# A change to a kernel

A Trainium2 kernel in raw Bass. Each change is traced through the code before it is run; then its result is given, and at the end why.

## The inputs

From the reference program:

~~~python
kernel_name = 'mk_gnn_preln_d2_gnn_r8_3f8e70'
~~~

The reference program's inputs, by name, type and shape:

~~~text
x: float32 [12500, 64]
src: int32 [212500]
dst: int32 [212500]
edge_attr_64: float32 [212500, 64]
L0_gnn_Wl: float32 [3, 64, 64]
L0_gnn_Wr: float32 [3, 64, 64]
L0_gnn_b: float32 [3, 64]
L1_gnn_W0: float32 [128, 64]
L1_gnn_b0: float32 [64]
L1_gnn_W1: float32 [64, 64]
L1_gnn_b1: float32 [64]
L1_gnn_W2: float32 [64, 64]
L1_gnn_b2: float32 [64]
~~~

## The kernel

This version passes the check below. Parts that the changes do not touch are left out, as marked.

~~~python
from contextlib import ExitStack
import concourse.bass as bass
from concourse import mybir
F32 = mybir.dt.float32
F16 = mybir.dt.float16
BF16 = mybir.dt.bfloat16
F8 = mybir.dt.float8e4
F8E5 = mybir.dt.float8e5
I32 = mybir.dt.int32
U8 = mybir.dt.uint8
U16 = mybir.dt.uint16
ALU = mybir.AluOpType
ACT = mybir.ActivationFunctionType
AX = mybir.AxisListType
N = 12500
E = 212500
D = 64
LAYERS = 3
EPS = 1e-5
GP = 125
GT = N // GP
GE = E // GP
P = 128
LO = 125
HI = N // LO
G = 5
NB = 26
DB = 375
BLOCK = DB + LO
SUBS = BLOCK // LO
SKEW = 3
DENSE = NB * DB
TILES_D = DENSE // LO
TILES_S = HI - TILES_D
NG = N // G
NT = NG // LO
DG = DB // G
HI2 = HI // 2
HALF = HI2 * G
COLS = HALF + G
NO_COL = 510
WORDS = HI2 * DB
# ... lines 43 to 47 left out
W = TRI * PER_GROUP
C_WORDS = 63
L_WORDS = 32
ONE_E5 = 0x3C
BYTE_STEP = 0x20
PS_SLOTS = 2
ROW = 425
ROWS = E // ROW
ROW_SLOTS = 13
HEADS = 4
# ... lines 58 to 63 stand in the diff
MAX_H = 60000.0
CHUNKS = 5
CHUNK = HI // CHUNKS
CHUNK_WORDS = WORDS // CHUNKS
SR = 17
NS = E // (LO * SR)
SPAN = 152
S_WORDS = SPAN // 4
SE_WORDS = N + SPAN
GC = TILES_S + 1
FIRST_S = NS - GC
SP_FIRST = DENSE - 2 * LO
SP_COLS = N - SP_FIRST + SPAN
# ... lines 77 to 82 left out
assert HEADS * LO * ROW == E and NO_COL % G == 0 and NT * LO * G == N and PARTS[-1][1] * LO >= NB * DG
assert all(h % CHUNK != CHUNK - 1 and h < HI - 1 for h in PACED)
assert LO * SR * NS == E and TILES_S == NB - 1 - SKEW and ROW * ROWS == E
def dense_path(nc, x, src, dst, attr, Wl, Wr, b, W0, b0, W1, b1, W2, b2, out, verdict, used, kept):
    with ExitStack() as ctx:
        def sb(name, shape, dt=F32, stack=ctx):
            return stack.enter_context(nc.sbuf_tensor(name, shape, dt))
        def pb(name, shape, dt=F32, stack=ctx):
            return stack.enter_context(nc.psum_tensor(name, shape, dt))
        def sem(name, stack=ctx):
            used.append(stack.enter_context(nc.semaphore(name)))
            return used[-1]
        def pool_dma_sem(name):
            return kept.enter_context(nc.semaphore(name))
        matrix = nc.dram_tensor("matrix", (NB, P, WORDS), U16).ap()
# ... lines 98 to 103 stand in the diff
        low = sb("low", [P, NG], F16)
        col = sb("col", [P, NG], F16)
        rel_word = sb("rel_word", [LO, NS * SR], U16)
        rel_value = sb("rel_value", [LO, NS * SR], BF16)
        base_i = sb("base_i", [1, NS], I32)
        base_sp = sb("base_sp", [1, GC], I32)
        gidx = sb("gidx", [P, GC * SR], I32)
        ident = sb("ident", [P, P])
        wl = sb("wl", [P, LAYERS, D])
        wr = sb("wr", [D + 1, LAYERS, D])
        w0a = sb("w0a", [P, D])
        w0v = sb("w0v", [D, D])
        w1 = sb("w1", [D, D])
        w2 = sb("w2", [D, D])
        b01 = sb("b01", [D, 2])
        b2_bc = sb("b2_bc", [LO, D])
        flags = sb("flags", [P, 4])
        ps_build = [pb(f"ps_build{i}", [P, 2, 512]) for i in range(PS_SLOTS)]
        ps_S = [pb(f"ps_S{i}", [P, 512]) for i in range(2)]
# ... lines 123 to 128 stand in the diff
        with ExitStack() as part:
            def psb(name, shape, dt=F32):
# ... lines 131 to 137 stand in the diff
            lim = lim_all[0:LO, :]
            ones = psb("ones", [1, P])
# ... lines 140 to 145 stand in the diff
            row_i = psb("row_i", [LO, NT], I32)
            begin_f = psb("begin_f", [LO, NT])
            begin_i = psb("begin_i", [LO, NT], I32)
            rows_all = psb("rows", [P, ROW_SLOTS, ROW], I32)
            rows = rows_all[0:LO, :, :]
# ... lines 151 to 157 stand in the diff
            off_T = lim_all[:, :].bitcast(BF16)
# ... lines 159 to 166 stand in the diff
                :, EQ_SLOTS * NG // 2:EQ_SLOTS * NG // 2 + HT_SLOTS // 2 * BLOCK].rearrange("p (s c) -> p s c", c=BLOCK)
            hT_sb = [a[:, k, :] for a in (hT_own, hT_more) for k in range(HT_SLOTS // 2)]
            prep_sems = []
            def ps(name):
                prep_sems.append(sem("p_" + name, part))
                return prep_sems[-1]
            ld_x, ld_heads, ld_w = ps("ld_x"), ps("ld_heads"), ps("ld_w")
            heads_f_ok, under_ok, heads_ps, row_ok, begin_ok, c_ok = (
# ... lines 175 to 193 stand in the diff
            @block.sync
# ... lines 195 to 216 stand in the diff
                for t in range(NB):
# ... lines 218 to 232 stand in the diff
            @block.gpsimd
            def _(pool):
                nc.gpsimd.iota(lim, pattern=[[G, NG]], base=0, channel_multiplier=0).then_inc(limits_ok, 1)
# ... lines 236 to 241 stand in the diff
                nc.gpsimd.memset(ident[:, :], 0.0).then_inc(pool_step, 1)
                nc.gpsimd.memset(flags[:, :], 0.0).then_inc(constants, 1)
# ... lines 244 to 341 stand in the diff
                def step(ins):
                    count[0] += 1
                    ins.then_inc(dve_step, 1)
                    dve.wait_ge(dve_step, count[0])
# ... lines 346 to 410 stand in the diff
                                        turn[:, 0, 0:LATE_TURNS].unsqueeze(2).broadcast_to((1, LATE_TURNS, LATE)), ALU.is_lt).then_inc(dve_step, 1)
                nc.vector.tensor_scalar(below[0:1, nl:nl + FIRST_S], base_f[:, 0:FIRST_S], float(DENSE - SPAN), None, ALU.is_gt).then_inc(dve_step, 1)
                nc.vector.tensor_tensor(below[0:1, nl + FIRST_S:nl + NS], base_f[:, FIRST_S:NS], turn[:, 1, 0:GC], ALU.is_lt).then_inc(dve_step, 1)
                nc.vector.tensor_scalar(base_f[:, FIRST_S:NS], base_f[:, FIRST_S:NS], -float(SP_FIRST), 0.0, ALU.add, ALU.max).then_inc(dve_step, 1)
                count[0] += 4
                dve.wait_ge(dve_step, count[0])
# ... lines 417 to 453 stand in the diff
        def counts(a, q):
            row = a[0:LO, (q // 2) * DB:(q // 2 + 1) * DB].bitcast(F8)
            return row.rearrange("p (w b) -> p w b", b=2)[:, :, q % 2]
        def tile_of(q):
            return q // 2 + HI2 * (q % 2)
        rcb = sb("rcb", [P, BLOCK])
        hT_in = sb("hT_in", [D + 1, BLOCK])
        h_rows = sb("h_rows", [LO, SUBS, D])
        scaled = sb("scaled", [P, BLOCK])
        hT_out = hT_in[0:D, :]
        halves = sb("halves", [LO, SUBS, 2 * D], F16)
        big = sb("big", [LO, SUBS, D])
        top = sb("top", [LO, 2])
        S_sp = sb("S_sp", [P, SP_COLS])
        ramp_s = sb("ramp_s", [LO, SR, S_WORDS], U16)
        here_s = sb("here_s", [LO, SR, S_WORDS], U16)
        onehot_s = sb("onehot_s", [P, 3, SR, S_WORDS], I32)
        chunk_in = [[sem(f"chunk_in{l}_{c}") for c in range(CHUNKS)] for l in range(1, LAYERS)]
        def load_chunk(sp, l, t, c):
            at = slice(c * CHUNK_WORDS, (c + 1) * CHUNK_WORDS)
            sp.dma_start(A0[:, at], matrix[bass.ds(t, 1), :, at].rearrange("o p c -> (o p) c")).then_inc(chunk_in[l - 1][c], 16)
        def hold(eng, turns, sem_, value, *more):
# ... lines 476 to 503 left out
        def gather_pool(pool, nd, l, G2, pace):
            nc.gpsimd.memset(S_sp[:, :], 0.0).then_inc(nd.gzero, 1)
            for g in range(GC):
                if g >= 2:
                    pool.wait_ge(nd.gsummed, g - 1)
                for r in range(SR):
                    if r >= 1:
                        pool.wait_ge(*pace(g, r))
                    nc.gpsimd.indirect_dma_start(
                        out=G2[g % 2][:, 2 * D * r:2 * D * (r + 1)], out_offset=None, in_=h_tab[l][:, :],
                        in_offset=bass.IndirectOffsetOnAxis(ap=gidx[:, SR * g + r:SR * g + r + 1], axis=0)).then_inc(nd.gath[g % 2], 16)
# ... lines 515 to 626 left out
        with ExitStack() as part:
# ... lines 628 to 639 left out
            byte_of, word_i, shift, base, value = (
# ... lines 641 to 679 left out
            def _(sp):
                def body(m, par):
                    i = m * 2 + par
                    if does(i, 1):
                        hold(sp, sp_turns, act_evacuated, i * (UNITS - BATCHES))
                        hold(sp, sp_turns, dve_evacuated, i * BATCHES)
                        for c in range(CHUNKS):
                            at = slice(c * CHUNK_WORDS, (c + 1) * CHUNK_WORDS)
                            sp.dma_start(matrix[bass.ds(i - 1, 1), :, at].rearrange("o p c -> (o p) c"),
                                         A[1 - par][:, at]).then_inc(a_stored[1 - par], 16)
# ... lines 690 to 692 left out
                        node_sp_store(sp, nd, 0, i - 2)
                    if does(i, 1):
                        node_sp_load_turned(sp, nd, 0, i - 1)
                    if fixed(i) and i == NB:
                        sp.wait_ge(a_stored[0], 16 * CHUNKS * (NB // 2))
# ... lines 698 to 703 stand in the diff
            @block.gpsimd
            def _(pool):
                nc.gpsimd.iota(ramp[:, :, :], pattern=[[0, W], [1, C_WORDS]], base=0, channel_multiplier=0).then_inc(ramp_ok, 1)
# ... lines 707 to 712 stand in the diff
            @block.tensor
            def _(pe):
                pe.wait_ge(ramp_ok, 5)
                def body(m, par):
                    i = m * 2 + par
# ... lines 718 to 749 left out
            def _(act):
# ... lines 751 to 768 left out
            def _(dve):
# ... lines 770 to 773 left out
                    def step(ins, k):
                        ins.then_inc(code_step, 1)
                        dve.wait_ge(code_step, i * 8 + k)
# ... lines 777 to 842 left out
        SE = A1S[:, :]
# ... lines 844 to 1229 left out
def general_path(nc, x, src, dst, attr, Wl, Wr, b, W0, b0, W1, b1, W2, b2, out):
    with ExitStack() as ctx:
        def sb(name, shape, dt=F32):
            return ctx.enter_context(nc.sbuf_tensor("g_" + name, shape, dt))
        def pb(name, shape, dt=F32):
            return ctx.enter_context(nc.psum_tensor("g_" + name, shape, dt))
        def sem(name):
            return ctx.enter_context(nc.semaphore("g_" + name))
# ... lines 1238 to 1240 left out
        X = sb("X", [GP, GT, D])
        H = sb("H", [GP, GT, D])
        S = sb("S", [GP, GT, D + 1])
        rcnt = sb("rcnt", [GP, GT])
        stat = sb("stat", [GP, 2, GT])
        src_i = sb("src_i", [GP, GE], I32)
        dst_i = sb("dst_i", [GP, GE], I32)
        ident = sb("ident", [GP, GP])
        earlier = sb("earlier", [GP, GP])
# ... lines 1250 to 1264 left out
        w1 = sb("w1", [D, D])
        w2 = sb("w2", [D, D])
        bias = sb("bias", [GP, LAYERS + 1, D])
# ... lines 1268 to 1391 left out
                        def step(ins, k):
                            ins.then_inc(dve_step, 1)
                            dve.wait_ge(dve_step, 6 * j + k)
# ... lines 1395 to 1461 left out
                        def step(ins, k):
                            ins.then_inc(dve_step, 1)
                            dve.wait_ge(dve_step, 3 * t + 2 + k)
# ... lines 1465 to 1538 left out
~~~

## The check

Each version is built for the chip and then run in the instruction-level simulator with its race detector on. The run must end, and the outputs must be finite and agree with the reference within bounds. A version can fail by a data race, a semaphore race, a deadlock, NaN or inf, wrong values, a read of memory that it has not written, or a refusal by the build. The simulator fills memory that was never written with NaN and refuses most reads of bytes that still belong to an earlier tile.

## Change 1, to the kernel above

~~~diff
--- before.py
+++ after.py
@@ -58,6 +58,13 @@
 EQ_SLOTS = 3
 HT_SLOTS = 6
 PARTS = ((0, 8), (8, 12), (12, 16))
+LANDS = ((0, 8), (8, 16), (16, 20))
+BEGINS = ((0, 10), (10, 16), (16, 20))
+HEAD_PARTS = ((0, 8), (8, 20))
+TURNED = (13, 20)
+FLAT = E // LO
+VALUE_BITS = 0x4270
+VALUE_STEP = 10
 COUNT_MAX = 15.5
 A_SCALE = 512.0
 LOW_SCALE = 2048.0
@@ -98,6 +105,7 @@
         h_T = [nc.dram_tensor(f"h_T{i}", (D, NB * BLOCK), F32).ap() for i in range(LAYERS)]
         rcnt_d = nc.dram_tensor("rcnt_d", (1, NB * BLOCK), F32).ap()
         rcnt_n = nc.dram_tensor("rcnt_n", (1, N), F32).ap()
+        packed = nc.dram_tensor("packed", (E,), I32).ap()
         h_tab = [nc.dram_tensor(f"h_tab{i}", (N, 2 * D), F16).ap() for i in range(LAYERS)]
         H_all = [sb(f"H{i}", [P, HI, 2 * D], F16) for i in range(2)]
         H = [h[0:LO, :, :] for h in H_all]
@@ -123,6 +131,7 @@
         ps_mix = pb("ps_mix", [P, 512])
         ps_turn = pb("ps_turn", [P, 512])
         constants = sem("constants")
+        tab_stored, cnt_stored = sem("tab_stored"), sem("cnt_stored")
         sp_turns, act_turns, pe_turns, pool_turns = sem("sp_turns"), sem("act_turns"), sem("pe_turns"), sem("pool_turns")
         def by_tile(a):
             return a.rearrange("(h p) d -> p h d", p=LO)
@@ -131,7 +140,7 @@
                 return sb("p_" + name, shape, dt, part)
             X = psb("X", [LO, HI, D])
             Y = psb("Y", [LO, HI, D])
-            stat = psb("stat", [LO, 3, HI])
+            bias_c = psb("bias_c", [P, 4])
             heads_i = psb("heads_i", [LO, HEADS], I32)
             heads_f = psb("heads_f", [LO, HEADS])
             lim_all = psb("lim", [P, NG], U16)
@@ -140,6 +149,7 @@
             ones_h = psb("ones_h", [P, 1], BF16)
             limit_i = psb("limit_i", [LO, NT], I32)
             limit = psb("limit", [LO, NT])
+            limit_no = psb("limit_no", [LO, NT])
             turn_i = psb("turn_i", [1, 2, NB], I32)
             turn = psb("turn", [1, 2, NB])
             row_f = psb("row_f", [LO, NT])
@@ -151,7 +161,12 @@
             below = psb("below", [LO, 512])
             work = psb("work", [P, 3, NT, P])
             ws_f, off, hi_f = (work[0:LO, k, :, :] for k in range(3))
-            ws, wd = ws_f.bitcast(I32), off.bitcast(I32)
+            window = ws_f.bitcast(I32)
+            halfwords = window.rearrange("p t e -> p (t e)").bitcast(U16).rearrange("p (t e k) -> p t e k", t=NT, k=2)
+            w_src, w_dst = halfwords[:, :, :, 0], halfwords[:, :, :, 1]
+            staged = H_all[1][0:LO, :, :].rearrange("p h d -> p (h d)").bitcast(I32)
+            src_c, dst_c, pair = (staged[:, FLAT * k:FLAT * (k + 1)] for k in range(3))
+            pair_halves = pair.bitcast(U16).rearrange("p (c k) -> p c k", k=2)
             under = [work[0:LO, k, :, :].rearrange("p t e -> p (t e)").bitcast(BF16)[:, q * NG:(q + 1) * NG]
                      for k in (0, 2) for q in range(2)]
             ok = X[:, 0:2 * NT, :].rearrange("p h d -> p (h d)").rearrange("p (t e) -> p t e", t=NT)
@@ -159,8 +174,9 @@
             equal = rows_all[:, :, :].rearrange("p s c -> p (s c)").bitcast(BF16)[:, 0:EQ_SLOTS * NG].rearrange(
                 "p (s c) -> p s c", s=EQ_SLOTS)
             rel_i = psb("rel_i", [LO, NS, SR], I32)
+            rel_n = rel_i[:, :, :].rearrange("p s r -> p (s r)")
+            rel_half = rel_n.bitcast(U16).rearrange("p (c k) -> p c k", k=2)[:, :, 0]
             base_f = psb("base_f", [1, NS])
-            Y2 = X[:, :, :].rearrange("p h d -> p (h d)")
             cnt = psb("cnt", [LO, NT, G])
             hT_own = psb("hT_own", [D, HT_SLOTS // 2, BLOCK])
             hT_more = rows_all[0:D, :, :].rearrange("p s c -> p (s c)").bitcast(F32)[
@@ -175,19 +191,23 @@
                 ps("heads_f_ok"), ps("under_ok"), ps("heads_ps"), ps("row_ok"), ps("begin_ok"), ps("c_ok"))
             row_in = [pool_dma_sem(f"p_row_in{i}") for i in range(ROW_SLOTS)]
             row_used, limits_ok = ps("row_used"), ps("limits_ok")
-            dst_in, src_in = pool_dma_sem("p_dst_in"), [pool_dma_sem(f"p_src_in{i}") for i in range(len(PARTS))]
-            idx_turned, idx_copied, dve_step, act_step = ps("idx_turned"), ps("idx_copied"), ps("dve_step"), ps("act_step")
+            pk_in = [pool_dma_sem(f"p_pk_in{i}") for i in range(len(LANDS))]
+            ld_dst, ld_src, paired, pk_stored = ps("ld_dst"), ps("ld_src"), ps("paired"), ps("pk_stored")
+            idx_turned, idx_copied, dve_step = ps("idx_turned"), ps("idx_copied"), ps("dve_step")
             varied, rooted, normed, h_turned, h_copied = (
                 ps("varied"), ps("rooted"), ps("normed"), ps("h_turned"), ps("h_copied"))
             h_stored = [ps(f"h_stored{i}") for i in range(HT_SLOTS)]
-            squared, centred, cnt_ok, cnt_stored, pool_step, halved = (
-                ps("squared"), ps("centred"), ps("cnt_ok"), ps("cnt_stored"), ps("pool_step"), ps("halved"))
+            squared, centred, cnt_ok, pool_step, halved = (
+                ps("squared"), ps("centred"), ps("cnt_ok"), ps("pool_step"), ps("halved"))
+            tiles_ok, apart, biases = ps("tiles_ok"), ps("apart"), ps("biases")
             off_ok, off_turned, off_copied, equal_ok, counted_ok = (
                 ps("off_ok"), ps("off_turned"), ps("off_copied"), ps("equal_ok"), ps("counted_ok"))
             ld_gidx, gidx_zero, rows_h = ps("ld_gidx"), ps("gidx_zero"), ps("rows_h")
             ld_rel, base_f_ok, base_ps = ps("ld_rel"), ps("base_f_ok"), ps("base_ps")
             ps_off = [ps_build[i][:, 1, :] for i in range(2)]
             ps_cnt = ps_turn[0:LO, 128:128 + NT * G]
+            mean, spread = ps_S[1][0:LO, 0:HI], ps_S[1][0:LO, HI:2 * HI]
+            ps_heads = [ps_turn[0:LO, 0:NT], ps_S[0][0:LO, 0:NT]]
             block = part.enter_context(nc.Block())
             def fours(first, last):
                 return [(t, min(t + 4, last)) for t in range(first, last, 4)]
@@ -195,22 +215,13 @@
             def _(sp):
                 sp.dma_start(heads_i[:, :], dst.rearrange("(p k c) -> p k c", k=HEADS, c=ROW)[:, :, 0],
                              allow_slow_non_contiguous=True).then_inc(ld_heads, 16)
-                sp.dma_start(X[:, :, :], by_tile(x)).then_inc(ld_x, 16)
+                sp.dma_start(dst_c, dst.rearrange("(p c) -> p c", p=LO)).then_inc(ld_dst, 16)
+                sp.dma_start(X[:, 0:HI2, :], by_tile(x)[:, 0:HI2, :]).then_inc(ld_x, 16)
+                sp.wait_ge(paired, 2)
+                sp.dma_start(packed.rearrange("(p c) -> p c", p=LO), pair).then_inc(pk_stored, 16)
                 sp.dma_start(base_i[:, :], dst.rearrange("(o s c) -> o s c", o=1, c=LO * SR)[:, :, 0],
                              allow_slow_non_contiguous=True).then_inc(ld_rel, 16)
                 sp.dma_start(rel_i[:, :, :], dst.rearrange("(s p r) -> p s r", p=LO, r=SR)).then_inc(ld_rel, 16)
-                sp.dma_start(wl[0:D, :, :], Wl.rearrange("l i o -> i l o")).then_inc(ld_w, 16)
-                sp.dma_start(wl[D:P, :, :], Wl.rearrange("l i o -> i l o")).then_inc(ld_w, 16)
-                sp.dma_start(wr[0:D, :, :], Wr.rearrange("l i o -> i l o")).then_inc(ld_w, 16)
-                sp.dma_start(wr[D:D + 1, :, :], b.unsqueeze(0)).then_inc(ld_w, 16)
-                sp.dma_start(w0a[0:D, :], W0[0:D, :]).then_inc(ld_w, 16)
-                sp.dma_start(w0a[D:P, :], W0[0:D, :]).then_inc(ld_w, 16)
-                sp.dma_start(w0v[:, :], W0[D:2 * D, :]).then_inc(ld_w, 16)
-                sp.dma_start(w1[:, :], W1).then_inc(ld_w, 16)
-                sp.dma_start(w2[:, :], W2).then_inc(ld_w, 16)
-                sp.dma_start(b01[:, 0:1], b0.unsqueeze(1)).then_inc(ld_w, 16)
-                sp.dma_start(b01[:, 1:2], b1.unsqueeze(1)).then_inc(ld_w, 16)
-                sp.dma_start(b2_bc[:, :], b2.unsqueeze(0).broadcast_to((LO, D))).then_inc(ld_w, 16)
                 sp.wait_ge(gidx_zero, 1)
                 sp.dma_start(gidx[0:LO, :].rearrange("p (s r) -> p s r", r=SR),
                              src.rearrange("(s p r) -> p s r", p=LO, r=SR)[:, FIRST_S:NS, :]).then_inc(ld_gidx, 16)
@@ -218,15 +229,14 @@
                     sp.wait_ge(h_copied, t + 1)
                     sp.dma_start(h_T[0][:, BLOCK * t:BLOCK * (t + 1)], hT_sb[t % HT_SLOTS]).then_inc(h_stored[t % HT_SLOTS], 16)
                 sp.wait_ge(rows_h, 1)
-                sp.dma_start(h_tab[0].rearrange("(h p) d -> p h d", p=LO), H[0][:, :, :]).then_inc(ld_gidx, 16)
+                sp.dma_start(h_tab[0].rearrange("(h p) d -> p h d", p=LO), H[0][:, :, :]).then_inc(tab_stored, 16)
                 sp.wait_ge(cnt_ok, 1)
                 sp.dma_start(rcnt_n.rearrange("o (t p f) -> (o p) t f", p=LO, f=G), cnt[:, :, :]).then_inc(cnt_stored, 16)
                 sp.wait_ge(cnt_stored, 16)
                 blocks = rcnt_d.rearrange("o (b c) -> (o b) c", c=BLOCK)
                 sp.dma_start(blocks[:, 0:DB], rcnt_n[:, 0:DENSE].rearrange("o (b c) -> (o b) c", c=DB)).then_inc(cnt_stored, 16)
                 sp.dma_start(blocks[SKEW:NB - 1, DB:BLOCK], rcnt_n[:, DENSE:N].rearrange("o (b c) -> (o b) c", c=LO)).then_inc(cnt_stored, 16)
-                sp.wait_ge(cnt_stored, 48)
-                sp.wait_ge(ld_gidx, 32)
+                sp.wait_ge(ld_gidx, 16)
                 for k in range(HT_SLOTS):
                     sp.wait_ge(h_stored[k], 16 * len(range(k, NB, HT_SLOTS)))
                 sp.wait_ge(ld_w, 16 * 12)
@@ -236,6 +246,8 @@
                 nc.gpsimd.iota(limit_i[:, :], pattern=[[LO * G, NT]], base=0, channel_multiplier=G).then_inc(limits_ok, 1)
                 nc.gpsimd.iota(turn_i[:, 0, :], pattern=[[DB, NB]], base=0, channel_multiplier=0).then_inc(limits_ok, 1)
                 nc.gpsimd.iota(turn_i[:, 1, :], pattern=[[LO, NB]], base=SP_FIRST, channel_multiplier=0).then_inc(limits_ok, 1)
+                for k, value in enumerate((float(NO_COL), -float(LO // 2), float(NO_COL - G // 2), -float(LO // 2) / LO)):
+                    nc.gpsimd.memset(bias_c[:, k:k + 1], value).then_inc(biases, 1)
                 nc.gpsimd.memset(ones_h[:, :], 1.0).then_inc(constants, 1)
                 nc.gpsimd.memset(ones[:, :], 1.0).then_inc(constants, 1)
                 nc.gpsimd.memset(gidx[:, :], 0).then_inc(gidx_zero, 1)
@@ -244,98 +256,144 @@
                 pool.wait_ge(pool_step, 1)
                 nc.gpsimd.affine_select(out=ident[:, :], in_=ident[:, :], compare_op=ALU.not_equal, fill=1.0,
                                         base=0, pattern=[[-1, P]], channel_multiplier=1).then_inc(constants, 1)
-                pool.wait_ge(row_ok, 1)
-                for t in range(NT):
-                    if t >= ROW_SLOTS:
-                        pool.wait_ge(row_used, t - ROW_SLOTS + 1)
-                    nc.gpsimd.indirect_dma_start(
-                        out=rows[:, t % ROW_SLOTS, :], out_offset=None, in_=dst.rearrange("(r c) -> r c", c=ROW),
-                        in_offset=bass.IndirectOffsetOnAxis(ap=row_i[:, t:t + 1], axis=0)).then_inc(row_in[t % ROW_SLOTS], 16)
-                pool.wait_ge(begin_ok, 1)
-                for t in range(NT):
-                    nc.gpsimd.indirect_dma_start(
-                        out=wd[:, t, :], out_offset=None, in_=dst.unsqueeze(1),
-                        in_offset=bass.IndirectOffsetOnAxis(ap=begin_i[:, t:t + 1], axis=0)).then_inc(dst_in, 16)
-                for k, (first, last) in enumerate(PARTS):
+                for k, (first, last) in enumerate(HEAD_PARTS):
+                    pool.wait_ge(row_ok, k + 1)
                     for t in range(first, last):
+                        if t >= ROW_SLOTS:
+                            pool.wait_ge(row_used, t - ROW_SLOTS + 1)
                         nc.gpsimd.indirect_dma_start(
-                            out=ws[:, t, :], out_offset=None, in_=src.unsqueeze(1),
-                            in_offset=bass.IndirectOffsetOnAxis(ap=begin_i[:, t:t + 1], axis=0)).then_inc(src_in[k], 16)
-                pool.wait_ge(dst_in, 16 * NT)
-                for k, (first, last) in enumerate(PARTS):
-                    pool.wait_ge(src_in[k], 16 * (last - first))
+                            out=rows[:, t % ROW_SLOTS, :], out_offset=None, in_=dst.rearrange("(r c) -> r c", c=ROW),
+                            in_offset=bass.IndirectOffsetOnAxis(ap=row_i[:, t:t + 1], axis=0)).then_inc(row_in[t % ROW_SLOTS], 16)
+                pool.wait_ge(pk_stored, 16)
+                for k, (first, last) in enumerate(BEGINS):
+                    pool.wait_ge(begin_ok, k + 1)
+                    for t in range(first, last):
+                        part_ = [t < end for _, end in LANDS].index(True)
+                        nc.gpsimd.indirect_dma_start(
+                            out=window[:, t, :], out_offset=None, in_=packed.unsqueeze(1),
+                            in_offset=bass.IndirectOffsetOnAxis(ap=begin_i[:, t:t + 1], axis=0)).then_inc(pk_in[part_], 16)
+                for k, (first, last) in enumerate(LANDS):
+                    pool.wait_ge(pk_in[k], 16 * (last - first))
             @block.tensor
             def _(pe):
                 pe.wait_ge(constants, 4)
                 pe.wait_ge(under_ok, HEADS)
-                for t in range(NT):
-                    for k in range(HEADS):
-                        last = nc.tensor.matmul(ps_turn[0:LO, t:t + 1], under[k][:, LO * t:LO * (t + 1)], ones_h[0:LO, :],
-                                                start=k == 0, stop=k == HEADS - 1)
-                last.then_inc(heads_ps, 1)
+                for n, part_ in enumerate(HEAD_PARTS):
+                    for t in range(*part_):
+                        for k in range(HEADS):
+                            last = nc.tensor.matmul(ps_heads[n][:, t:t + 1], under[k][:, LO * t:LO * (t + 1)], ones_h[0:LO, :],
+                                                    start=k == 0, stop=k == HEADS - 1)
+                    last.then_inc(heads_ps, 1)
                 pe.wait_ge(base_f_ok, 1)
                 nc.tensor.matmul(ps_mix[0:LO, 0:NS], ones[:, 0:LO], base_f[:, :], start=True, stop=True).then_inc(base_ps, 1)
-                pe.wait_ge(normed, 1)
-                for t in range(NB):
-                    if t >= 2:
-                        pe.wait_ge(h_copied, t - 1)
-                    tiles = [3 * t, 3 * t + 1, 3 * t + 2, t - SKEW + TILES_D if SKEW <= t < NB - 1 else 0]
-                    for k in range(SUBS):
-                        last = nc.tensor.transpose(ps_build[t % 2][0:D, 0, LO * k:LO * (k + 1)], Y[:, tiles[k], :], ident[0:LO, 0:LO])
-                    last.then_inc(h_turned, 1)
-                pe.wait_ge(off_ok, 1)
-                for n, (first, last_) in enumerate(fours(0, NT)):
-                    if n >= 2:
-                        pe.wait_ge(off_copied, n - 1)
+                def turn_h(first, last_):
                     for t in range(first, last_):
-                        last = nc.tensor.transpose(ps_off[n % 2][:, LO * (t - first):LO * (t - first + 1)], off[:, t, :],
-                                                   ident[0:LO, 0:LO])
-                    last.then_inc(off_turned, 1)
-                n = 0
-                for k, part_ in enumerate(PARTS):
-                    if k == 1:
-                        for f in range(G):
-                            pe.wait_ge(equal_ok, f + 1)
-                            for t in range(NT):
-                                last = nc.tensor.matmul(ps_cnt[:, NT * f + t:NT * f + t + 1], equal[:, f % EQ_SLOTS, LO * t:LO * (t + 1)],
-                                                        ones_h[:, :], start=True, stop=True)
-                            last.then_inc(counted_ok, 1)
+                        if t >= 2:
+                            pe.wait_ge(h_copied, t - 1)
+                        tiles = [3 * t, 3 * t + 1, 3 * t + 2, t - SKEW + TILES_D if SKEW <= t < NB - 1 else 0]
+                        for k in range(SUBS):
+                            last = nc.tensor.transpose(ps_build[t % 2][0:D, 0, LO * k:LO * (k + 1)], Y[:, tiles[k], :], ident[0:LO, 0:LO])
+                        last.then_inc(h_turned, 1)
+                def turn_off():
+                    for n, (first, last_) in enumerate(fours(0, NT)):
+                        pe.wait_ge(off_ok, [last_ <= end for _, end in LANDS].index(True) + 1)
+                        if n >= 2:
+                            pe.wait_ge(off_copied, n - 1)
+                        for t in range(first, last_):
+                            last = nc.tensor.transpose(ps_off[n % 2][:, LO * (t - first):LO * (t - first + 1)], off[:, t, :],
+                                                       ident[0:LO, 0:LO])
+                        last.then_inc(off_turned, 1)
+                def turn_source(k):
                     pe.wait_ge(c_ok, k + 1)
-                    for first, last_ in fours(*part_):
-                        if n >= 1:
-                            pe.wait_ge(idx_copied, n)
+                    for first, last_ in fours(*PARTS[k]):
+                        if first:
+                            pe.wait_ge(idx_copied, first // 4)
                         for t in range(first, last_):
                             at = slice(LO * (t - first), LO * (t - first + 1))
                             nc.tensor.transpose(ps_S[0][:, at], ws_f[:, t, :], ident[0:LO, 0:LO])
                             last = nc.tensor.transpose(ps_S[1][:, at], hi_f[:, t, :], ident[0:LO, 0:LO])
                         last.then_inc(idx_turned, 1)
-                        n += 1
+                def count(first, last_):
+                    for f in range(first, last_):
+                        pe.wait_ge(equal_ok, f + 1)
+                        for t in range(NT):
+                            last = nc.tensor.matmul(ps_cnt[:, NT * f + t:NT * f + t + 1], equal[:, f % EQ_SLOTS, LO * t:LO * (t + 1)],
+                                                    ones_h[:, :], start=True, stop=True)
+                        last.then_inc(counted_ok, 1)
+                pe.wait_ge(normed, 1)
+                turn_h(0, TURNED[0])
+                turn_off()
+                turn_h(TURNED[0], TURNED[1])
+                turn_source(0)
+                turn_h(TURNED[1], NB)
+                count(0, EQ_SLOTS)
+                turn_source(1)
+                count(EQ_SLOTS, G)
+                turn_source(2)
             @block.scalar
             def _(act):
+                act.dma_start(src_c, src.rearrange("(p c) -> p c", p=LO)).then_inc(ld_src, 16)
+                act.dma_start(X[:, HI2:HI, :], by_tile(x)[:, HI2:HI, :]).then_inc(ld_x, 16)
+                act.dma_start(wl[0:D, :, :], Wl.rearrange("l i o -> i l o")).then_inc(ld_w, 16)
+                act.dma_start(wl[D:P, :, :], Wl.rearrange("l i o -> i l o")).then_inc(ld_w, 16)
+                act.dma_start(wr[0:D, :, :], Wr.rearrange("l i o -> i l o")).then_inc(ld_w, 16)
+                act.dma_start(wr[D:D + 1, :, :], b.unsqueeze(0)).then_inc(ld_w, 16)
+                act.dma_start(w0a[0:D, :], W0[0:D, :]).then_inc(ld_w, 16)
+                act.dma_start(w0a[D:P, :], W0[0:D, :]).then_inc(ld_w, 16)
+                act.dma_start(w0v[:, :], W0[D:2 * D, :]).then_inc(ld_w, 16)
+                act.dma_start(w1[:, :], W1).then_inc(ld_w, 16)
+                act.dma_start(w2[:, :], W2).then_inc(ld_w, 16)
+                act.dma_start(b01[:, 0:1], b0.unsqueeze(1)).then_inc(ld_w, 16)
+                act.dma_start(b01[:, 1:2], b1.unsqueeze(1)).then_inc(ld_w, 16)
+                act.dma_start(b2_bc[:, :], b2.unsqueeze(0).broadcast_to((LO, D))).then_inc(ld_w, 16)
+                act.wait_ge(ld_dst, 16)
+                nc.scalar.copy(pair_halves[:, :, 1], dst_c).then_inc(paired, 1)
+                act.wait_ge(ld_src, 16)
+                nc.scalar.copy(pair_halves[:, :, 0], src_c).then_inc(paired, 1)
+                act.wait_ge(biases, 4)
                 act.wait_ge(centred, 1)
                 nc.scalar.activation(X[:, :, :], Y[:, :, :], ACT.Square).then_inc(squared, 1)
                 act.wait_ge(varied, 1)
-                nc.scalar.activation(stat[:, 1, :], stat[:, 1, :], ACT.Sqrt).then_inc(rooted, 1)
+                nc.scalar.activation(spread, spread, ACT.Sqrt).then_inc(rooted, 1)
                 act.wait_ge(normed, 1)
-                nc.scalar.activation(H[0][:, :, 0:D], Y[:, :, :], ACT.Relu, scale=1.0 / LOW_SCALE).then_inc(act_step, 1)
-                act.wait_ge(act_step, 1)
-                nc.scalar.activation(X[:, :, :], H[0][:, :, 0:D], ACT.Copy, scale=LOW_SCALE).then_inc(halved, 1)
-                for t in range(NB):
-                    act.wait_ge(h_turned, t + 1)
-                    if t >= HT_SLOTS:
-                        act.wait_ge(h_stored[t % HT_SLOTS], 16 * (t // HT_SLOTS))
-                    nc.scalar.activation(hT_sb[t % HT_SLOTS], ps_build[t % 2][0:D, 0, 0:BLOCK], ACT.Relu,
-                                         scale=1.0 / LOW_SCALE).then_inc(h_copied, 1)
+                nc.scalar.activation(H[0][:, :, 0:D], Y[:, :, :], ACT.Copy, scale=1.0 / LOW_SCALE).then_inc(halved, 1)
+                def tiles(k):
+                    at = slice(*LANDS[k])
+                    act.wait_ge(pk_in[k], 16 * (LANDS[k][1] - LANDS[k][0]))
+                    nc.scalar.activation(hi_f[:, at, :], w_src[:, at, :], ACT.Identity, scale=1.0 / LO,
+                                         bias=bias_c[0:LO, 3:4]).then_inc(tiles_ok, 1)
+                def distances(k):
+                    at = slice(*LANDS[k])
+                    act.wait_ge(off_ok, k + 1)
+                    nc.scalar.activation(ok[:, at, :], off[:, at, :], ACT.Abs, bias=bias_c[0:LO, 2:3]).then_inc(apart, 1)
+                def copy_h(first, last):
+                    for t in range(first, last):
+                        act.wait_ge(h_turned, t + 1)
+                        if t >= HT_SLOTS:
+                            act.wait_ge(h_stored[t % HT_SLOTS], 16 * (t // HT_SLOTS))
+                        nc.scalar.activation(hT_sb[t % HT_SLOTS], ps_build[t % 2][0:D, 0, 0:BLOCK], ACT.Copy,
+                                             scale=1.0 / LOW_SCALE).then_inc(h_copied, 1)
+                def copy_source(k):
+                    for first, last in fours(*PARTS[k]):
+                        act.wait_ge(idx_turned, first // 4 + 1)
+                        nc.scalar.activation(low[:, LO * first:LO * last], ps_S[0][:, 0:LO * (last - first)], ACT.Identity,
+                                             bias=bias_c[:, 1:2])
+                        nc.scalar.activation(col[:, LO * first:LO * last], ps_S[1][:, 0:LO * (last - first)], ACT.Identity,
+                                             bias=bias_c[:, 0:1]).then_inc(idx_copied, 1)
+                tiles(0)
+                tiles(1)
+                copy_h(0, TURNED[0])
+                distances(0)
+                distances(1)
                 for n, (first, last) in enumerate(fours(0, NT)):
                     act.wait_ge(off_turned, n + 1)
-                    nc.scalar.copy(off_T[:, LO * first:LO * last], ps_off[n % 2][:, 0:LO * (last - first)]).then_inc(off_copied, 1)
-                n = 0
-                for part_ in PARTS:
-                    for first, last in fours(*part_):
-                        n += 1
-                        act.wait_ge(idx_turned, n)
-                        nc.scalar.copy(low[:, LO * first:LO * last], ps_S[0][:, 0:LO * (last - first)])
-                        nc.scalar.copy(col[:, LO * first:LO * last], ps_S[1][:, 0:LO * (last - first)]).then_inc(idx_copied, 1)
+                    nc.scalar.activation(off_T[:, LO * first:LO * last], ps_off[n % 2][:, 0:LO * (last - first)], ACT.Identity,
+                                         bias=bias_c[:, 0:1]).then_inc(off_copied, 1)
+                copy_h(TURNED[0], TURNED[1])
+                copy_source(0)
+                copy_h(TURNED[1], NB)
+                copy_source(1)
+                copy_source(2)
             @block.vector
             def _(dve):
                 count = [0]
@@ -346,65 +404,64 @@
                 dve.wait_ge(limits_ok, 4)
                 nc.vector.tensor_copy(limit[:, :], limit_i[:, :]).then_inc(dve_step, 1)
                 nc.vector.tensor_copy(turn[:, :, :], turn_i[:, :, :]).then_inc(dve_step, 1)
-                count[0] += 2
+                nc.vector.tensor_scalar(limit_no[:, :], limit_i[:, :], float(NO_COL), None, ALU.add).then_inc(dve_step, 1)
+                count[0] += 3
                 dve.wait_ge(ld_heads, 16)
                 nc.vector.tensor_copy(heads_f[:, :], heads_i[:, :]).then_inc(heads_f_ok, 1)
                 dve.wait_ge(heads_f_ok, 1)
                 for k in range(HEADS):
                     nc.vector.tensor_scalar(under[k], lim, heads_f[:, k:k + 1], None,
                                             ALU.is_gt).then_inc(under_ok, 1)
-                dve.wait_ge(heads_ps, 1)
-                step(nc.vector.tensor_scalar(row_f[:, :], ps_turn[0:LO, 0:NT], -1.0, 0.0, ALU.add, ALU.max))
-                nc.vector.tensor_copy(row_i[:, :], row_f[:, :]).then_inc(row_ok, 1)
-                for t in range(NT):
-                    dve.wait_ge(row_in[t % ROW_SLOTS], 16 * (t // ROW_SLOTS + 1))
-                    nc.vector.tensor_scalar(below[:, 0:ROW], rows[:, t % ROW_SLOTS, :], limit[:, t:t + 1], 0.0, ALU.is_lt, ALU.add,
-                                            accum_out=begin_f[:, t:t + 1]).then_inc(row_used, 1)
-                    dve.wait_ge(row_used, t + 1)
-                step(nc.vector.scalar_tensor_tensor(begin_f[:, :], row_f[:, :], float(ROW), begin_f[:, :], ALU.mult, ALU.add))
-                step(nc.vector.tensor_scalar(begin_f[:, :], begin_f[:, :], float(E - P), None, ALU.min))
-                nc.vector.tensor_copy(begin_i[:, :], begin_f[:, :]).then_inc(begin_ok, 1)
-                dve.wait_ge(ld_x, 16)
-                m = stat[:, 0, :]
-                step(nc.vector.tensor_reduce(m, X[:, :, :], AX.X, ALU.add))
-                step(nc.vector.tensor_scalar(m, m, 1.0 / D, None, ALU.mult))
-                nc.vector.tensor_tensor(Y[:, :, :], X[:, :, :], m.unsqueeze(2).broadcast_to((LO, HI, D)),
+                for k, part_ in enumerate(HEAD_PARTS):
+                    at = slice(*part_)
+                    dve.wait_ge(heads_ps, k + 1)
+                    step(nc.vector.tensor_scalar(row_f[:, at], ps_heads[k][:, at], -1.0, 0.0, ALU.add, ALU.max))
+                    nc.vector.tensor_copy(row_i[:, at], row_f[:, at]).then_inc(row_ok, 1)
+                def search(first, last):
+                    for t in range(first, last):
+                        dve.wait_ge(row_in[t % ROW_SLOTS], 16 * (t // ROW_SLOTS + 1))
+                        nc.vector.tensor_scalar(below[:, 0:ROW], rows[:, t % ROW_SLOTS, :], limit[:, t:t + 1], 0.0, ALU.is_lt, ALU.add,
+                                                accum_out=begin_f[:, t:t + 1]).then_inc(row_used, 1)
+                        dve.wait_ge(row_used, t + 1)
+                def begins(first, last):
+                    at = slice(first, last)
+                    step(nc.vector.scalar_tensor_tensor(begin_f[:, at], row_f[:, at], float(ROW), begin_f[:, at], ALU.mult, ALU.add))
+                    step(nc.vector.tensor_scalar(begin_f[:, at], begin_f[:, at], float(E - P), None, ALU.min))
+                    nc.vector.tensor_copy(begin_i[:, at], begin_f[:, at]).then_inc(begin_ok, 1)
+                search(0, 6)
+                dve.wait_ge(ld_x, 32)
+                step(nc.vector.tensor_reduce(mean, X[:, :, :], AX.X, ALU.add))
+                search(6, 10)
+                begins(*BEGINS[0])
+                step(nc.vector.tensor_scalar(mean, mean, 1.0 / D, None, ALU.mult))
+                nc.vector.tensor_tensor(Y[:, :, :], X[:, :, :], mean.unsqueeze(2).broadcast_to((LO, HI, D)),
                                         ALU.subtract).then_inc(centred, 1)
+                search(*BEGINS[1])
+                begins(*BEGINS[1])
+                search(*BEGINS[2])
+                begins(*BEGINS[2])
                 dve.wait_ge(squared, 1)
-                v = stat[:, 1, :]
-                step(nc.vector.tensor_reduce(v, X[:, :, :], AX.X, ALU.add))
-                nc.vector.tensor_scalar(v, v, 1.0 / D, EPS, ALU.mult, ALU.add).then_inc(varied, 1)
-                dve.wait_ge(rooted, 1)
-                step(nc.vector.reciprocal(v, v))
-                step(nc.vector.tensor_scalar(v, v, LOW_SCALE, None, ALU.mult))
-                nc.vector.tensor_tensor(Y[:, :, :], Y[:, :, :], v.unsqueeze(2).broadcast_to((LO, HI, D)), ALU.mult).then_inc(normed, 1)
+                step(nc.vector.tensor_reduce(spread, X[:, :, :], AX.X, ALU.add))
+                nc.vector.tensor_scalar(spread, spread, 1.0 / D, EPS, ALU.mult, ALU.add).then_inc(varied, 1)
                 dve.wait_ge(ld_rel, 32)
                 nc.vector.tensor_copy(base_f[:, :], base_i[:, :]).then_inc(base_f_ok, 1)
-                dve.wait_ge(ld_w, 16 * 12)
-                step(nc.vector.tensor_scalar(wl[0:D, :, :], wl[0:D, :, :], A_SCALE, None, ALU.mult))
-                step(nc.vector.tensor_scalar(wl[D:P, :, :], wl[D:P, :, :], A_SCALE / LOW_SCALE, None, ALU.mult))
-                step(nc.vector.tensor_scalar(w0a[D:P, :], w0a[D:P, :], 1.0 / LOW_SCALE, None, ALU.mult))
-                dve.wait_ge(halved, 1)
-                step(nc.vector.scalar_tensor_tensor(H[0][:, :, D:2 * D], Y[:, :, :], 0.0, X[:, :, :], ALU.max, ALU.subtract))
-                dve.sem_inc(rows_h, 1)
-                rel_f = Y2[:, NS * SR:2 * NS * SR]
-                rel3 = rel_f.rearrange("p (s r) -> p s r", r=SR)
-                step(nc.vector.tensor_copy(rel3, rel_i[:, :, :]))
+                dve.wait_ge(rooted, 1)
+                step(nc.vector.reciprocal(spread, spread))
+                step(nc.vector.tensor_scalar(spread, spread, LOW_SCALE, None, ALU.mult))
+                dve.wait_ge(centred, 1)
+                nc.vector.scalar_tensor_tensor(Y[:, :, :], Y[:, :, :], 0.0, spread.unsqueeze(2).broadcast_to((LO, HI, D)),
+                                               ALU.max, ALU.mult).then_inc(normed, 1)
                 dve.wait_ge(base_ps, 1)
-                step(nc.vector.tensor_tensor(rel3, rel3, ps_mix[0:LO, 0:NS].unsqueeze(2).broadcast_to((LO, NS, SR)), ALU.subtract))
-                in_span = Y2[:, 0:NS * SR]
-                rel_n = rel_i[:, :, :].rearrange("p s r -> p (s r)")
-                rel_m = Y2[:, 2 * NS * SR:3 * NS * SR].bitcast(I32)
-                step(nc.vector.tensor_copy(rel_n, rel_f))
-                step(nc.vector.tensor_scalar(rel_m, rel_n, 2, None, ALU.logical_shift_right))
-                step(nc.vector.tensor_copy(rel_word[:, :], rel_m))
-                step(nc.vector.tensor_scalar(rel_n, rel_n, 3, 3, ALU.bitwise_and, ALU.logical_shift_left))
-                step(nc.vector.memset(rel_m, ONE_E5))
-                step(nc.vector.tensor_tensor(rel_m, rel_m, rel_n, ALU.logical_shift_left))
-                step(nc.vector.tensor_copy(rel_value[:, :], rel_m))
-                step(nc.vector.tensor_scalar(in_span, rel_f, 0.0, None, ALU.is_ge))
-                step(nc.vector.scalar_tensor_tensor(in_span, rel_f, SPAN - 0.5, in_span, ALU.is_lt, ALU.mult))
-                step(nc.vector.tensor_reduce(flags[0:LO, 1:2], in_span, AX.X, ALU.add))
+                step(nc.vector.tensor_tensor(rel_i[:, :, :], rel_i[:, :, :], ps_mix[0:LO, 0:NS].unsqueeze(2).broadcast_to((LO, NS, SR)),
+                                             ALU.subtract))
+                nc.vector.tensor_scalar(rel_word[:, :], rel_half, 2, None, ALU.logical_shift_right).then_inc(dve_step, 1)
+                nc.vector.tensor_scalar(rel_value[:, :].bitcast(U16), rel_half, 3, VALUE_STEP, ALU.bitwise_and,
+                                        ALU.logical_shift_left).then_inc(dve_step, 1)
+                count[0] += 2
+                dve.wait_ge(dve_step, count[0])
+                step(nc.vector.tensor_scalar(rel_value[:, :].bitcast(U16), rel_value[:, :].bitcast(U16), VALUE_BITS, None, ALU.bitwise_or))
+                step(nc.vector.tensor_scalar(rel_n.bitcast(F32), rel_half, SPAN - 0.5, 0.0, ALU.is_lt, ALU.add,
+                                             accum_out=flags[0:LO, 1:2]))
                 wrong, nl = row_f[0:1, 0:1], LATE * LATE_TURNS
                 nc.vector.tensor_tensor(below[0:1, 0:nl].rearrange("p (t k) -> p t k", k=LATE),
                                         base_f[:, FIRST_E - NS + EARLY_ALL:FIRST_E].rearrange("p (t k) -> p t k", k=LATE),
@@ -417,37 +474,47 @@
                 step(nc.vector.tensor_scalar(base_sp[:, :], base_f[:, FIRST_S:NS], float(SP_COLS - SPAN), None, ALU.min))
                 step(nc.vector.tensor_reduce(wrong, below[0:1, 0:nl + NS], AX.X, ALU.max))
                 step(nc.vector.tensor_scalar(flags[0:1, 3:4], wrong, 2.0 * MAX_H, None, ALU.mult))
-                dve.wait_ge(dst_in, 16 * NT)
-                step(nc.vector.tensor_copy(off, wd))
-                step(nc.vector.tensor_tensor(off, off, limit[:, :].unsqueeze(2).broadcast_to((LO, NT, P)), ALU.subtract))
-                dve.sem_inc(off_ok, 1)
-                step(nc.vector.tensor_scalar(ok, off, 0.0, None, ALU.is_ge))
-                step(nc.vector.scalar_tensor_tensor(ok, off, G - 0.5, ok, ALU.is_lt, ALU.mult))
-                step(nc.vector.scalar_tensor_tensor(ok, off, -float(NO_COL), ok, ALU.add, ALU.mult))
+                dve.wait_ge(halved, 1)
+                nc.vector.scalar_tensor_tensor(H[0][:, :, D:2 * D], H[0][:, :, 0:D], -LOW_SCALE, Y[:, :, :], ALU.mult,
+                                               ALU.add).then_inc(rows_h, 1)
+                for k, (first, last) in enumerate(LANDS):
+                    at = slice(first, last)
+                    dve.wait_ge(pk_in[k], 16 * (last - first))
+                    nc.vector.tensor_tensor(off[:, at, :], w_dst[:, at, :], limit_no[:, at].unsqueeze(2).broadcast_to((LO, last - first, P)),
+                                            ALU.subtract).then_inc(off_ok, 1)
                 magic = 1.5 * 2.0 ** 23
-                shifted = NO_COL // G
                 def source(k, first, last):
                     at = slice(first, last)
-                    dve.wait_ge(src_in[k], 16 * (last - first))
-                    step(nc.vector.tensor_scalar(ws_f[:, at, :], ws[:, at, :], float(shifted * LO - LO // 2), None, ALU.add))
-                    step(nc.vector.tensor_scalar(hi_f[:, at, :], ws_f[:, at, :], 1.0 / LO, magic, ALU.mult, ALU.add))
-                    step(nc.vector.tensor_scalar(hi_f[:, at, :], hi_f[:, at, :], magic, None, ALU.subtract))
-                    step(nc.vector.scalar_tensor_tensor(ws_f[:, at, :], hi_f[:, at, :], -float(LO), ws_f[:, at, :], ALU.mult, ALU.add))
+                    land = [last <= end for _, end in LANDS].index(True)
+                    dve.wait_ge(tiles_ok, land + 1)
+                    step(nc.vector.tensor_scalar(hi_f[:, at, :], hi_f[:, at, :], magic, magic, ALU.add, ALU.subtract))
+                    nc.vector.scalar_tensor_tensor(ws_f[:, at, :], hi_f[:, at, :], -float(LO), w_src[:, at, :], ALU.mult, ALU.add).then_inc(dve_step, 1)
+                    dve.wait_ge(apart, land + 1)
+                    nc.vector.scalar_tensor_tensor(ok[:, at, :], ok[:, at, :], G / 2, off[:, at, :], ALU.is_lt, ALU.mult).then_inc(dve_step, 1)
+                    count[0] += 2
+                    dve.wait_ge(dve_step, count[0])
                     nc.vector.scalar_tensor_tensor(hi_f[:, at, :], hi_f[:, at, :], float(G), ok[:, at, :], ALU.mult, ALU.add).then_inc(c_ok, 1)
+                def equals(first, last):
+                    for f in range(first, last):
+                        if f >= EQ_SLOTS:
+                            dve.wait_ge(counted_ok, f - EQ_SLOTS + 1)
+                        nc.vector.tensor_scalar(equal[:, f % EQ_SLOTS, :], off_T, float(f), None, ALU.is_equal).then_inc(equal_ok, 1)
                 source(0, *PARTS[0])
                 dve.wait_ge(off_copied, len(fours(0, NT)))
-                for f in range(G):
-                    if f == EQ_SLOTS:
-                        source(1, *PARTS[1])
-                    if f >= EQ_SLOTS:
-                        dve.wait_ge(counted_ok, f - EQ_SLOTS + 1)
-                    nc.vector.tensor_scalar(equal[:, f % EQ_SLOTS, :], off_T, float(f), None, ALU.is_equal).then_inc(equal_ok, 1)
+                equals(0, EQ_SLOTS)
+                source(1, *PARTS[1])
+                equals(EQ_SLOTS, G)
+                source(2, *PARTS[2])
+                dve.wait_ge(ld_w, 16 * 12)
+                nc.vector.tensor_scalar(wl[0:D, :, :], wl[0:D, :, :], A_SCALE, None, ALU.mult).then_inc(dve_step, 1)
+                nc.vector.tensor_scalar(wl[D:P, :, :], wl[D:P, :, :], A_SCALE / LOW_SCALE, None, ALU.mult).then_inc(dve_step, 1)
+                nc.vector.tensor_scalar(w0a[D:P, :], w0a[D:P, :], 1.0 / LOW_SCALE, None, ALU.mult).then_inc(dve_step, 1)
+                count[0] += 3
                 dve.wait_ge(counted_ok, G)
+                dve.wait_ge(dve_step, count[0])
                 step(nc.vector.tensor_reduce(flags[0:LO, 0:1], ps_cnt, AX.X, ALU.add))
                 step(nc.vector.tensor_scalar(cnt[:, :, :].rearrange("p t f -> p f t"), ps_cnt.rearrange("p (f t) -> p f t", f=G), 1.0, None, ALU.max))
                 nc.vector.reciprocal(cnt[:, :, :], cnt[:, :, :]).then_inc(cnt_ok, 1)
-                for k in range(2, len(PARTS)):
-                    source(k, *PARTS[k])
         A0 = sb("A0", [P, WORDS + DB + 1], U16)
         A1S = sb("A1S", [P, SE_WORDS])
         A1 = A1S[:, :].bitcast(U16)
@@ -698,6 +765,7 @@
                         sp.wait_ge(nd.summed, NB - 1)
                         for c in range(CHUNKS):
                             load_chunk(sp, 1, 0, c)
+                sp.wait_ge(cnt_stored, 48)
                 turns(sp, body)
                 sp.wait_ge(a_stored[1], 16 * CHUNKS * (NB // 2))
                 node_sp_all_stored(sp, nd)
@@ -707,6 +775,7 @@
                 nc.gpsimd.iota(ramp_s[:, :, :], pattern=[[0, SR], [1, S_WORDS]], base=0, channel_multiplier=0).then_inc(ramp_ok, 1)
                 nc.gpsimd.memset(onehot_c[:, :, :, C_WORDS:C_WORDS + 1], ONE_E5).then_inc(ramp_ok, 1)
                 nc.gpsimd.memset(base[:, 1, :], ONE_E5).then_inc(ramp_ok, 1)
+                pool.wait_ge(tab_stored, 16)
                 gather_pool(pool, nd, 0, G2, lambda g, r: (built, g * UNITS + r * UNITS // SR))
                 for s_ in prep_sems:
                     pool.sem_clear(s_)
~~~

### Trace

1. Hunks in order.
   - Constants `LANDS`, `BEGINS`, `HEAD_PARTS`, `TURNED`, `FLAT`, `VALUE_BITS` and `VALUE_STEP` are new.
   - DRAM `packed` is new. `cnt_stored` moves to the outer scope, and `tab_stored` is new there.
   - `stat` goes. `bias_c` and `limit_no` come. `window`, `w_src` and `w_dst` view work slot 0. `src_c`, `dst_c` and `pair` live in `H_all[1]`.
   - New semaphores are added. `mean` and `spread` sit in `ps_S[1]`, and `ps_heads` in `ps_turn` and `ps_S[0]`.
   - SP: x is split, `packed` is stored, the weight loads move to ACT, and the waits for 48 and for the table store move into the next block.
   - Pool: bias memsets, split row gathers, one packed gather.
   - PE and ACT: interleaved order, with constants added as biases.
   - DVE: split search, rel arithmetic in U16, new source formula.
   - Next block: `sp.wait_ge(cnt_stored, 48)` and `pool.wait_ge(tab_stored, 16)`.

2. Staging size. `FLAT` = 212500/125 = 1700 words, so three pieces take 5100 words. `H_all[1]` has 100*128 fp16 = 6400 words. ACT writes half 1 after `ld_dst` and half 0 after `ld_src`, SP stores after `paired` 2, and Pool gathers after `pk_stored` 16. Node ids stay below 12500, so U16 is exact and src is the low half. Ordered.

3. Does the packed gather overwrite `under` while PE still reads it? `under` uses work slots 0 and 2. The first window gather needs `begin_ok` 1, set after `search(6, 10)`. Rows 8 and 9 are gathered only after `row_ok` 2, which follows `heads_ps` 2, the end of all the head matmuls. `hi_f` is written after `pk_in[0]`, later still. Closed by `search(6, 10)` preceding `begins(*BEGINS[0])`.

4. Row ring, 13 slots. t=13 needs `row_used` 1 and t=19 needs 7. `search(0, 6)` gives 6 and `search(6, 10)` gives 10. `search(6, 10)` itself needs only rows 6 to 9, which the Pool issues before t=13. No cycle. `pk_in` totals are 128, 128 and 64, and each wait asks for the full total.

5. PSUM banks. PE writes heads 8 to 19 in `ps_S[0]` while DVE reads heads 0 to 7 in `ps_turn`: different banks. `mean` and `spread` share `ps_S[1]`; ACT's Sqrt waits on `varied`, and DVE touches only SBUF until `rooted`. PE enters `ps_S[1]` only after `c_ok` 1. Each VectorE instruction has one PSUM tensor input, with fp32 writes, as the Trainium skill's PSUM page requires. The off transposes use bank 1 of `ps_build`, h uses bank 0. No collision.

6. Normalisation. Y becomes max(Y,0)*spread in place. DVE waits for `squared`, `rooted` and `centred` first. ACT sets H low = Y/2048, then after `halved` DVE writes -2048*H + Y, equal to the old relu(Y) minus the rounded part. Y is not altered afterwards, so PE's transposes read stable data. `rows_h` rides on the writing instruction, and its wait chain includes ACT's half.

7. Source arithmetic. `off` = dst - limit - 510. The Abs bias is 508, giving |dst-limit-2| < 2.5, exactly f in 0..4. `hi` = round(src/125 - 0.496); fractions span ±0.496, against rounding errors near 1e-5. c = 5*hi + (f-510 or 0), and col adds 510, giving 5*hi+f or 5*hi+510: the old values. low = src-125*hi-62: the old value. `off_T` adds 510 back before bf16, so 0..4 are exact.

8. In-place words. Is `ws_f` written over window halves that are still needed? `w_dst` is read for all lands earlier on DVE, and the `step` on `hi_f` waits for a later DVE instruction. ACT's `w_src` read is closed by `tiles_ok`. Each element reads its own word before replacing it. `ok` in X is written by ACT after `off_ok`, long after the variance reduction's step. `PARTS` ends at 16, so lands 0 and 1 suffice for tiles and distances; 16 to 20 serve counts only.

9. PE against ACT. PE runs h 0-12, off 0-4, h 13-19, source 0, h 20-25, counts 0-2, source 1, counts 3-4, source 2. ACT: tiles, h 0-12, distances, off, h 13-19, source 0, h 20-25, source 1, source 2. Off group 4 needs `off_ok` 3 and `off_copied` 3. Source at first=8 needs `idx_copied` 2; two groups went before. DVE `equals(3,5)` needs `counted_ok` 1 and 2, which PE gives before waiting on `c_ok` 3. h at t=6 needs `h_stored[0]` 16, stored by SP, whose earlier waits (`paired`, `gidx_zero`) are independent. No cycle.

10. Shared bytes in `rows_all`. hT slots start at word 3750 and end at 5250 of 5525. All 20 row searches finish before DVE waits on `squared`, hence before `normed` and any h copy. `equal` ends at word 3750. Disjoint.

11. rel part. rel = dst - base goes in place as int32, and the low half shifted by 2 gives the word. 60 is bf16 0x4270; a factor 2^8 adds 8<<7 = 1<<10 to the pattern, and bits 10 and 11 of 0x4270 are zero, so OR equals multiply. A negative rel gives a large U16 and fails the `is_lt` test, so the flag matches the old sum. The flag instruction overwrites `rel_n` after both readers have been waited for. `flags` was zeroed before `constants` 4, which reaches DVE through PE. Correct.

12. Block boundary. The `cnt` read by the first DMA is waited at 16. The two DRAM copies and the `h_tab[0]` store may remain in flight, on semaphores outside `prep_sems`, so the later clears miss them. `sp.wait_ge(cnt_stored, 48)` precedes the SP turns and `pool.wait_ge(tab_stored, 16)` precedes the layer-0 gather. The node loads of the counts are in unprinted lines; their helper carries an SP name. `ld_w` 192 is still waited by SP and DVE, though now issued on ACT; `ld_x` is waited at 32.

13. Space falls: `stat` (1200 B) goes against 16 + 80 B. `bias_c` is covered by `act.wait_ge(biases, 4)` ahead of its first use. DVE's `limit_no` has its count of 3 and is covered by the first `step`. The semaphore total cannot be formed from the printed lines; growth is small.

14. Weighing. No fault was found. The riskiest new access is the window overwriting both `under` and its own halves; `row_ok` 2 before rows 8 and 9, and `tiles_ok`, close it. The remaining risk lies in the transfers left in flight across the block and in builder checks. The forecast is that it passes.

Verdict before the run: it passes the check (chance of passing: 83 in 100).

### Result

The version passed the check. It also gave the right result on a Trainium2 chip.

## Why change 1 passed

A near version failed with a data race:

~~~text
PsumBankConflict: PSUM bank conflict (core 0): DVE READ(ps_turn) and the earlier PE WRITE(ps_turn) both use PSUM bank 7, partitions 0-31, and nothing orders them: the earlier instruction is PE instruction #51 and engine DVE is only synchronized with PE instructions through #32.
Prior Instruction I-337 :  PE Matmult out=[dt.float32@ps_turn_set+12:[[512, 125], [1, 1]]] in=[dt.bfloat16@p_ones_h_set:[[1, 125], [1, 1]], dt.bfloat16@p_work_set+11740:[[15360, 125], [1, 125]]] start_tensor_calc=False stop_tensor_calc=False tile_size=(128, 128) tile_position=(0, 0) 
[cut]
~~~

From that version to this one:

~~~diff
--- before.py
+++ after.py
@@ -207,5 +207,6 @@
             ps_off = [ps_build[i][:, 1, :] for i in range(2)]
             ps_cnt = ps_turn[0:LO, 128:128 + NT * G]
-            mean, spread = ps_turn[0:LO, 256:256 + HI], ps_turn[0:LO, 384:384 + HI]
+            mean, spread = ps_S[1][0:LO, 0:HI], ps_S[1][0:LO, HI:2 * HI]
+            ps_heads = [ps_turn[0:LO, 0:NT], ps_S[0][0:LO, 0:NT]]
             block = part.enter_context(nc.Block())
             def fours(first, last):
@@ -278,8 +279,8 @@
                 pe.wait_ge(constants, 4)
                 pe.wait_ge(under_ok, HEADS)
-                for part_ in HEAD_PARTS:
+                for n, part_ in enumerate(HEAD_PARTS):
                     for t in range(*part_):
                         for k in range(HEADS):
-                            last = nc.tensor.matmul(ps_turn[0:LO, t:t + 1], under[k][:, LO * t:LO * (t + 1)], ones_h[0:LO, :],
+                            last = nc.tensor.matmul(ps_heads[n][:, t:t + 1], under[k][:, LO * t:LO * (t + 1)], ones_h[0:LO, :],
                                                     start=k == 0, stop=k == HEADS - 1)
                     last.then_inc(heads_ps, 1)
@@ -415,5 +416,5 @@
                     at = slice(*part_)
                     dve.wait_ge(heads_ps, k + 1)
-                    step(nc.vector.tensor_scalar(row_f[:, at], ps_turn[0:LO, at], -1.0, 0.0, ALU.add, ALU.max))
+                    step(nc.vector.tensor_scalar(row_f[:, at], ps_heads[k][:, at], -1.0, 0.0, ALU.add, ALU.max))
                     nc.vector.tensor_copy(row_i[:, at], row_f[:, at]).then_inc(row_ok, 1)
                 def search(first, last):
~~~

The new code splits the head search in two. DVE reads heads 0 to 7 after `dve.wait_ge(heads_ps, k + 1)` with k = 0, while PE already writes heads 8 to 19. The simulator's message shows the rule: two engines touching one PSUM bank and the same partitions need an order, even at different columns. The Trainium skill's PSUM page says the same per bank and 32-partition quadrant.

In the near version both groups stood in `ps_turn`. The first `heads_ps` increment rides on matmul 8 × 4 = 32, exactly the "through #32" of the message. PE #51 is the third matmul of t = 12 (48 + 3), and it writes `ps_turn_set+12`. DVE's read needs columns 0 to 7 only, yet the bank is the same.

The line that holds is `ps_heads = [ps_turn[0:LO, 0:NT], ps_S[0][0:LO, 0:NT]]`, used by both the matmul and DVE's `ps_heads[k][:, at]`. The second group is read after `heads_ps` 2, by when PE has finished it. PE next writes `ps_S[0]` after `c_ok` 1, which DVE raises much later.

`mean` and `spread` moved to `ps_S[1]` in the same edit. The message does not name them, and that move alone was not run.

The trace in hindsight. The forecast was right. Step 5 decided it: it set PE's heads 8 to 19 in `ps_S[0]` against DVE's read of heads 0 to 7 in `ps_turn`, and closed the pair on separate banks. That is the pair of the near version's message. Step 14 ranks the window overwrite as riskiest instead. Step 12 left the layer-0 loads of the counts to unprinted lines, and step 13 could not form the semaphore total; the pass settles both for the simulator and the build. The chip run gave the right result.

To carry over. When one matmul batch is split so that VectorE reads the first part while TensorE writes the rest, check that the two parts lie in different PSUM banks, since disjoint columns of one bank do not suffice.
